# A change to a kernel

A Trainium2 kernel in raw Bass. Each change is traced through the code before it is run; then its result is given, and at the end why.

## The inputs

From the reference program:

~~~python
kernel_name = 'mk_adaln_d1_jaxref_r8_d2fa8e'
~~~

The reference program's inputs, by name, type and shape:

~~~text
L0_attn_x: float32 [2, 512, 256]
L0_attn_w_qkv: float32 [256, 768]
L0_attn_w_o: float32 [256, 256]
L0_attn_dw1: float32 [256, 1, 4, 128]
L0_attn_qkw: float32 [1, 4, 128, 4, 16]
L0_attn_dd_w: float32 [256, 1, 64]
L0_ffn_router_w: float32 [256, 8]
L0_ffn_gate_w: float32 [8, 256, 256]
L0_ffn_up_w: float32 [8, 256, 256]
L0_ffn_down_w: float32 [8, 256, 256]
L0_ffn_shared_gate_w: float32 [256, 256]
L0_ffn_shared_up_w: float32 [256, 256]
L0_ffn_shared_down_w: float32 [256, 256]
L0_c: float32 [2, 256]
L0_wmod: float32 [256, 1536]
~~~

## The kernel

This version passes the check below. Parts that the changes do not touch are left out, as marked.

~~~python
import concourse.bass as bass
from concourse import mybir
from contextlib import ExitStack, contextmanager
P = 128
F32 = mybir.dt.float32
BF16 = mybir.dt.bfloat16
ALU = mybir.AluOpType
ACT = mybir.ActivationFunctionType
AX = mybir.AxisListType
MASKED = 1e30
class Done:
    def __init__(self, sem):
        self.sem, self.base, self.n = sem, 0, 0
    def mark(self, ins, by=1):
        ins.then_inc(self.sem, by)
        self.n += by
        return self.base + self.n
    def now(self):
        return self.base + self.n
    def enter(self, var, per):
        saved = (self.base, self.n)
        self.base, self.n = self.base + self.n + var * per, 0
# ... lines 23 to 25 left out
        self.base, self.n = saved[0], saved[1] + times * per
def adaln_layer(nc, x, w_qkv, w_oT, dw1, qkw, dd_w, router_w, gate_w, up_w, down_w,
                shared_gate, shared_up, shared_down, cT, wmod, slots_in, slots_out, out):
    BT, D = x.shape
    B = cT.shape[1]
    T = BT // B
    NT = BT // P
    TI = T // P
    KT = D // P
    C, _, M4 = qkw.shape
    N = M4 // 4
    HD = D // N
    R = 2
    G = N // 4
    E = router_w.shape[1]
# ... lines 41 to 45 left out
    TRI = [P * (t * (t + 1) // 2) for t in range(TI + 1)]
    TRK = [P * (TI * s - s * (s - 1) // 2) for s in range(TI + 1)]
    assert D == 256 and N == 16 and C == 4 and TI == 4 and F == D and E == 8
    assert NSLOT * P >= BT + E * (P - 1) and NSLOT % 4 == 0
    with ExitStack() as ctx:
        def sb(name, shape, dt=F32):
            return ctx.enter_context(nc.sbuf_tensor(name, shape, dt))
        def sem(name):
            return ctx.enter_context(nc.semaphore(name))
        bank = [ctx.enter_context(nc.psum_tensor(f"bank{i}", [P, 512], F32)) for i in range(8)]
        xs = sb("xs", [P, NT, D])
# ... lines 57 to 62 stand in the diff
        mean_var = sb("mean_var", [P, NT, 2])
        nw = sb("nw", [P, 3, 64])
# ... lines 65 to 74 left out
        W = sb("W", [P, NT, C * M4])
        DD = sb("DD", [P, NT, 64])
# ... lines 77 to 82 left out
        V = part(NT, D)
# ... lines 84 to 89 left out
        QC = sb("QC", [P, G, T])
        KC = sb("KC", [P, G, T])
        HQ = sb("HQ", [P, R, TRI[TI]])
# ... lines 93 to 126 stand in the diff
        back = stackv[:, NT * D:2 * NT * D].rearrange("p (t d) -> p t d", d=D)
# ... lines 128 to 134 stand in the diff
        rone = sb("rone", [P, NT, E])
        rank = sb("rank", [P, NT, E])
        eio = sb("eio", [P, E])
        rw_s = sb("rw_s", [P, KT, E])
        before = sb("before", [P, P])
# ... lines 140 to 148 left out
        d_x, d_c, d_wm, d_w, d_out = (sem(n) for n in ("d_x", "d_c", "d_wm", "d_w", "d_out"))
        d_zero, d_gu, d_shared, d_scatter = sem("d_zero"), sem("d_gu"), sem("d_shared"), sem("d_scatter")
        d_slot = [sem(f"d_slot{i}") for i in range(RING)]
# ... lines 152 to 158 stand in the diff
        h_ready, hT_mm, hT_ready = sem("h_ready"), sem("hT_mm"), sem("hT_ready")
        dwh_mm, g_sq, g_arg, g_tanh, g_ready = (sem(n) for n in ("dwh_mm", "g_sq", "g_arg", "g_tanh", "g_ready"))
# ... lines 161 to 170 stand in the diff
        half_ready, one_ready, rank_mm, rows_scaled, route_ready, slot_known = (
            sem(n) for n in ("half_ready", "one_ready", "rank_mm", "rows_scaled", "route_ready", "slot_known"))
# ... lines 173 to 182 stand in the diff
                saved = done.enter(var, per)
                yield var
                done.leave(saved, times, per)
        def run_groups(fori, step, lag):
# ... lines 187 to 201 stand in the diff
            if e is None:
                w = base
# ... lines 204 to 220 left out
        def _(sp):
# ... lines 222 to 234 left out
            def load_expert(base, gate, up, down, landed):
                g, d = expert_weights(base)
                sp.dma_start(g[:, :, 0:F], gate.rearrange("(k p) n -> p k n", p=P)).then_inc(landed, 16)
                sp.dma_start(g[:, :, F:2 * F], up.rearrange("(k p) n -> p k n", p=P)).then_inc(landed, 16)
                sp.dma_start(d, down.rearrange("(k p) n -> p k n", p=P)).then_inc(landed, 16)
            sp.wait_ge(hh_mm, B * 16)
# ... lines 241 to 247 stand in the diff
            with sp.Fori(0, NSLOT // RING) as i:
                for r in range(RING):
                    sp.wait_ge(y_ready, i * RING + (r + 1))
                    sp.dma_start(slots_out[bass.ds(i * (RING * P) + r * P, P), :], slot_y[:, r, :]).then_inc(d_y[r], 16)
            for t in range(NT):
                sp.wait_ge(out_ready, t + 1)
                sp.dma_start(out[P * t:P * (t + 1), :], xs[:, t, :]).then_inc(d_out, 16)
            sp.wait_ge(d_out, 16 * NT)
        @block.gpsimd
# ... lines 257 to 262 stand in the diff
                pool.affine_select(out=m[:, :], in_=m[:, :], compare_op=ALU.not_equal, fill=1.0,
                                   base=0, pattern=[[-1, P]], channel_multiplier=1)
            pool.affine_select(out=mask_b[:, :], in_=mask_b[:, :], compare_op=ALU.is_ge, fill=MASKED,
                               base=0, pattern=[[-1, P]], channel_multiplier=1)
# ... lines 267 to 270 left out
            pool.affine_select(out=before[:, :], in_=before[:, :], compare_op=ALU.is_ge, fill=0.0,
                               base=-1, pattern=[[1, P]], channel_multiplier=-1)
            pool.affine_select(out=below[:, :, :], in_=below[:, :, :], compare_op=ALU.is_ge, fill=0.0,
                               base=-1, pattern=[[1, E], [-1, E]], channel_multiplier=0)
            pool.iota(start_of[:, :], pattern=[[P, NT]], base=0, channel_multiplier=0,
                      allow_small_or_imprecise_dtypes=True)
            pool.iota(slot_no[:, :], pattern=[[1, NSLOT]], base=0, channel_multiplier=0,
                      allow_small_or_imprecise_dtypes=True)
            pool.iota(eio[:, :], pattern=[[1, E]], base=0, channel_multiplier=0,
# ... lines 280 to 319 stand in the diff
                pool.indirect_dma_start(out=slots_in[:, :], out_offset=bass.IndirectOffsetOnAxis(ap=row_of[:, t:t + 1], axis=0),
# ... lines 321 to 330 left out
            for t in range(NT):
                pool.indirect_dma_start(out=back[:, t, :], out_offset=None, in_=slots_out[:, :],
# ... lines 333 to 339 stand in the diff
            act.sem_inc(proj_copied, C_E)
            act.wait_ge(d_c, 16)
            act.activation(c_e[:, 0, :], c_s[:, :], ACT.Exp, scale=-1.0).then_inc(c_exp, 1)
# ... lines 343 to 366 left out
            with act.Fori(0, B) as b:
# ... lines 368 to 376 left out
                for t in range(TI):
                    for r in range(R):
                        n = 4 * t + 2 * r
                        act.wait_ge(hh_mm, b * 16 + (n + 1))
# ... lines 381 to 414 stand in the diff
                        act.activation(X[:, r, 0:P * (t + 1)], bank[r][:, 0:P * (t + 1)], ACT.Copy).then_inc(hp_ready, 1)
                    act.wait_ge(oT_mm, b * TI + t + 1)
                    act.activation(hT[:, 0, :, :], bank[3][:, 0:D].rearrange("p (k t) -> p k t", k=KT), ACT.Copy).then_inc(oT_ready, 1)
# ... lines 418 to 423 left out
            def step(i, j, last):
                def slot_transposed(j):
                    act.wait_ge(xT_mm, i * RING + (j + 1))
                    act.wait_ge(gu_mm, i * RING + (NT + j - 1))
                    act.activation(slot_xT[:, j % 2, :, :], bank[6 + j % 2][:, 0:D].rearrange("p (k t) -> p k t", k=KT), ACT.Copy).then_inc(xT_ready, 1)
                def tanh(j):
                    act.wait_ge(gu_mm, i * RING + (NT + j + 1))
                    act.wait_ge(hm_ready, i * RING + (NT + j - 1 + C_E))
                    act.activation(Y[:, j % 2, 0:F], bank[j % 2][:, 0:F], ACT.Tanh, scale=0.5).then_inc(th_ready, 1)
                def hidden_transposed(j):
                    act.wait_ge(hmT_mm, i * RING + (NT + j + 1 + C_E))
                    act.wait_ge(dn_mm, i * RING + (NT + j - 1 + C_E))
                    act.activation(hT[:, j % 2, :, :], bank[2 + j % 2][:, 0:F].rearrange("p (k t) -> p k t", k=KT), ACT.Copy).then_inc(hmT_ready, 1)
                if j >= 0 and there(j, last):
                    slot_transposed(j)
                if there(j - 2, last):
                    hidden_transposed(j - 2)
                if there(j - 1, last):
                    tanh(j - 1)
            run_experts(act.Fori, step)
        @block.vector
        def _(dve):
            done = Done(dve_done)
# ... lines 447 to 454 stand in the diff
            dve.wait_ge(ones_ready, 1)
            dve.wait_ge(c_exp, 1)
            wait(done.mark(dve.tensor_scalar(c_e[:, 1, :], c_e[:, 0, :], 1.0, None, ALU.add)))
            wait(done.mark(dve.reciprocal(c_e[:, 2, :], c_e[:, 1, :])))
            wait(done.mark(dve.tensor_tensor(c_e[:, 0, :], c_e[:, 2, :], c_s[:, :], ALU.mult)))
            for i in range(KT * B):
                ins = dve.tensor_scalar(c_rows[i], ones[:, :], c_e[:, 0, i:i + 1], None, ALU.mult)
# ... lines 462 to 516 left out
            w1 = W[:, :, :].rearrange("p t (c i n) -> p (t c) i n", c=C, i=4)[:, :, 0:2, :]
            done.mark(dve.tensor_tensor(w1, w1, bc(rrms[:, :].rearrange("p (a i) -> p a i", i=2), 3, N), ALU.mult))
            for o in (0, 2 * N):
# ... lines 520 to 528 stand in the diff
                    tile = b * TI + t
                    w = weights_of(tile)
                    q3 = QK[:, tile, 0:D].rearrange("p (n h) -> p n h", n=N)
# ... lines 532 to 539 left out
                    for r in range(R):
                        ins = dve.tensor_tensor(stack[1][:, r * D:(r + 1) * D].rearrange("p (n h) -> p n h", n=N), q3, bc(w[:, 0, r, :], 2, HD), ALU.mult)
                    ins.then_inc(stack_ready, 1)
                    dve.tensor_copy(kc[:, :, 0, :], k3)
                    dve.tensor_tensor(kc[:, :, 1, :], k3, bc(DD[:, tile, N:2 * N], 2, HD), ALU.mult).then_inc(stack_ready, 1)
# ... lines 545 to 558 stand in the diff
                for s in range(TI):
                    for r in range(R):
# ... lines 561 to 642 stand in the diff
                modulated(rows[:, t, :], t, t // TI, 4, 3).then_inc(h2_ready, 1)
# ... lines 644 to 676 left out
            def step(i, j, last):
                def hidden(j):
                    p = j % 2
                    dve.wait_ge(th_ready, i * RING + (NT + j + 1))
                    wait(done.mark(dve.scalar_tensor_tensor(Y[:, p, 0:F], Y[:, p, 0:F], 1.0, bank[p][:, 0:F], ALU.add, ALU.mult)))
                    dve.wait_ge(hmT_mm, i * RING + (NT + j - 1 + C_E))
                    dve.scalar_tensor_tensor(X[:, p, 0:F], bank[p][:, F:2 * F], 0.5, Y[:, p, 0:F], ALU.mult, ALU.mult).then_inc(hm_ready, 1)
                def output(j):
                    y = bank[4 + j % 2][:, 0:D]
                    dve.wait_ge(dn_mm, i * RING + (NT + j + 1 + C_E))
                    if j < 0:
                        t = NT + j
                        dve.tensor_tensor(ou[:, t % 2, :], y, mod[:, t // TI, 5 * D:6 * D], ALU.mult).then_inc(dn_read, 1)
                        dve.wait_ge(dn_read, t + 1 + C_E)
                        v = done.mark(dve.tensor_tensor(xs[:, t, :], xs[:, t, :], ou[:, t % 2, :], ALU.add))
                        wait(v)
                    else:
                        r = j % RING
                        dve.wait_ge(d_y[r], (i + j // RING + 1) * 16)
                        dve.tensor_copy(slot_y[:, r, :], y).then_inc(dn_read, 1)
                        dve.wait_ge(dn_read, i * RING + (NT + j + 1 + C_E))
                        dve.sem_inc(y_ready, 1)
                if there(j - 1, last):
                    hidden(j - 1)
                if there(j - 3, last):
                    output(j - 3)
            def fori(lo, hi):
                return counted(done, dve.Fori(lo, hi), hi - lo, RING)
            run_experts(fori, step)
            for t in range(NT):
# ... lines 707 to 709 left out
                wait(done.mark(dve.tensor_tensor(ou[:, t % 2, :], back[:, t, :], mod[:, t // TI, 5 * D:6 * D], ALU.mult)))
                dve.tensor_tensor(xs[:, t, :], xs[:, t, :], ou[:, t % 2, :], ALU.add).then_inc(out_ready, 1)
# ... lines 712 to 718 stand in the diff
            pe.wait_ge(d_wm, 16 * KT)
            for b in range(B):
# ... lines 721 to 752 left out
            with pe.Fori(0, B) as b:
# ... lines 754 to 768 left out
                for t in range(TI):
                    for r in range(R):
                        for side in range(2):
                            n = 4 * t + 2 * r + side
                            bk = bank[n % 8]
# ... lines 774 to 776 left out
                            for k in range(KT):
                                if side == 0:
                                    mm = pe.matmul(bk[:, 0:P * (t + 1)], QW[:, r * KT + k, P * t:P * (t + 1)], KTr[:, k, 0:P * (t + 1)], start=(k == 0), stop=(k == KT - 1))
                                else:
                                    mm = pe.matmul(bk[:, 0:P * (TI - t)], KW[:, r * KT + k, P * t:P * (t + 1)], QT[:, k, P * t:T], start=(k == 0), stop=(k == KT - 1))
                            mm.then_inc(hh_mm, 1)
# ... lines 783 to 798 stand in the diff
                                off = TRK[s] + P * (t - s)
# ... lines 800 to 837 stand in the diff
                        mm.then_inc(hp_mm, 1)
# ... lines 839 to 847 stand in the diff
                    pe.wait_ge(oT_ready, tile + 1)
                    for k in range(KT):
                        mm = pe.matmul(bank[3][:, D:2 * D], hT[:, 0, k, :], woT_s[:, k, :], start=(k == 0), stop=(k == KT - 1))
# ... lines 851 to 963 left out
~~~

## The check

Each version is built for the chip and then run in the instruction-level simulator with its race detector on. The run must end, and the outputs must be finite and agree with the reference within bounds. A version can fail by a data race, a semaphore race, a deadlock, NaN or inf, wrong values, a read of memory that it has not written, or a refusal by the build. The simulator fills memory that was never written with NaN and refuses most reads of bytes that still belong to an earlier tile.

## Change 1, to the kernel above

~~~diff
--- before.py
+++ after.py
@@ -57,6 +57,7 @@
         mod = sb("mod", [P, B, 6 * D])
         ident = sb("ident", [P, P])
         ident_b = sb("ident_b", [P, P], BF16)
+        zero_b = sb("zero_b", [P, P], BF16)
         mask_b = sb("mask_b", [P, P], BF16)
         ones = sb("ones", [P, P])
         stats = sb("stats", [P, NT, 6])
@@ -93,34 +94,40 @@
         HK = sb("HK", [P, R, TRK[TI]])
         Hp = early[:, :].rearrange("p (r n) -> p r n", r=R)
         O = sb("O", [P, TI, D])
-        Bp = sb("Bp", [P, TI, N, N])
-        Vb = sb("Vb", [P, TI, D])
+        VK = sb("VK", [P, TI, N, 2, HD])
         QCg = sb("QCg", [P, T])
         KCg = sb("KCg", [P, T])
         Wq2 = sb("Wq2", [P, TI, R, 4])
-        Wp1 = sb("Wp1", [P, TI, R, 4])
         Wk2 = sb("Wk2", [P, TI, R, 4])
         DG = sb("DG", [P, 2, TI, R, 2, P])
-        VP = sb("VP", [P, 2, TI, 2, D])
+        late4 = sb("late4", [P, 4096])
+        Hk = late4[:, 0:R * TRK[TI]].rearrange("p (r n) -> p r n", r=R)
+        VW = DG[:, 0, :, :, :, :].rearrange("p s r j c -> p s r (j c)")
         X = sb("X", [P, 4, T])
+        Xf = X[:, :, :].rearrange("p a n -> p (a n)")
+        XH = [Xf[:, 0:TRI[TI]], late4[:, R * TRK[TI]:R * TRK[TI] + TRI[TI]]]
         Y = sb("Y", [P, 2, T])
+        YT = [Y[:, 1, 2 * P:3 * P], Y[:, 1, 0:2 * P], Xf[:, TRI[TI]:TRI[TI] + 3 * P], Y[:, 0, :]]
+        hT = sb("hT", [P, 2, KT, P])
+        ZT = [Y[:, 1, 3 * P:4 * P], late4[:, R * TRK[TI] + TRI[TI]:], Xf[:, TRI[TI] + 3 * P:TRI[TI] + 6 * P],
+              hT[:, :, :, :].rearrange("p a k t -> p (a k t)")]
         PT = sb("PT", [P, 2, T])
         rowmin = sb("rowmin", [P, 4])
         rowsum = sb("rowsum", [P, 4])
         rsum = sb("rsum", [P, 4])
+        w1r = sb("w1r", [P, TI, R])
         ou = sb("ou", [P, 2, D])
         c_rows = [Y[:, i // 2, D + P * (i % 2):D + P * (i % 2) + P] for i in range(KT * B)]
-        hT = sb("hT", [P, 2, KT, P])
+        RD = O[:, :, :].rearrange("p a (b c) -> p (a b) c", b=2)
         h = Y[:, :, 0:D]
         late = DG[:, 1, :, :, :, :].rearrange("p a b c d -> p (a b c d)")
         gl = late[:, 0:1024].rearrange("p (a n) -> p a n", a=2)
         gh = late[:, 1024:2048].rearrange("p (a c t) -> p a c t", a=2, c=C)
         wmod_s = [QC[:, :, :].rearrange("p a b -> p (a b)")[:, 0:6 * D],
                   KC[:, :, :].rearrange("p a b -> p (a b)")[:, 0:6 * D]]
-        stackv = VP[:, :, :, :, :].rearrange("p a b c d -> p (a b c d)")
+        stackv = late4
         stack = [stackv[:, 512 * i:512 * i + 512] for i in range(5)]
         sq = DG[:, 0, :, :, :, :].rearrange("p a b c d -> p (a b c d)")[:, 0:1024]
-        bt = DG[:, 1, :, :, :, :].rearrange("p a b c d -> p (a b c d)")[:, 0:512]
         shared_s = QC[:, :, :].rearrange("p a b -> p (a b)")[:, 0:EW]
         x2T = late.rearrange("p (k t) -> p k t", k=KT)
         rows = stackv[:, 0:NT * D].rearrange("p (t d) -> p t d", d=D)
@@ -128,7 +135,7 @@
         zeros = stackv[:, 3 * 1024:3 * 1024 + D]
         RING = 4
         slot_x = sq.rearrange("p (r d) -> p r d", r=RING)
-        slot_y = Bp[:, :, :, :].rearrange("p s m n -> p s (m n)")
+        slot_y = PT[:, :, :].rearrange("p a (b d) -> p (a b) d", d=D)
         slot_xT = O[:, 0:2, :].rearrange("p s (k t) -> p s k t", k=KT)
         rl = sb("rl", [P, NT, E])
         rbest = sb("rbest", [P, NT])
@@ -152,7 +159,7 @@
         d_y = [sem(f"d_y{i}") for i in range(RING)]
         d_back = [sem(f"d_back{i}") for i in range(NT)]
         dve_done, pool_done = sem("dve_done"), sem("pool_done")
-        dve_step, pe_step = sem("dve_step"), sem("pe_step")
+        dve_step, pe_step, pool_step = sem("dve_step"), sem("pe_step"), sem("pool_step")
         pool_ready, ones_ready = sem("pool_ready"), sem("ones_ready")
         c_exp, c_ready, mod_mm, mod_copied = (sem(n) for n in ("c_exp", "c_ready", "mod_mm", "mod_copied"))
         var_ready, root_ready = sem("var_ready"), sem("root_ready")
@@ -161,10 +168,12 @@
         proj_mm, proj_copied = sem("proj_mm"), sem("proj_copied")
         stack_ready, stack_mm, stack_act, stack_dve = (sem(n) for n in ("stack_ready", "stack_mm", "stack_act", "stack_dve"))
         hh_mm, hq_copied, hk_copied = sem("hh_mm"), sem("hq_copied"), sem("hk_copied")
-        rows_ready, wk2_ready, pair_ready = sem("rows_ready"), sem("wk2_ready"), sem("pair_ready")
+        rows_ready, w2_ready, pair_ready, vw_ready = sem("rows_ready"), sem("w2_ready"), sem("pair_ready"), sem("vw_ready")
+        clear_mm, sums_clear, term_ready, rsum_ready, w1r_ready, rd_ready, hk_added = (
+            sem(n) for n in ("clear_mm", "sums_clear", "term_ready", "rsum_ready", "w1r_ready", "rd_ready", "hk_added"))
         logit_mm, logit_read, prod_ready = sem("logit_mm"), sem("logit_read"), sem("prod_ready")
-        exp_done, prob_ready, hp_added = sem("exp_done"), sem("prob_ready"), sem("hp_added")
-        pt_mm, pt_ready, pv_mm, o_read = sem("pt_mm"), sem("pt_ready"), sem("pv_mm"), sem("o_read")
+        exp_done, hp_added = sem("exp_done"), sem("hp_added")
+        pt_mm, pt_ready, pv_mm = sem("pt_mm"), sem("pt_ready"), sem("pv_mm")
         hp_mm, hp_ready, hv_mm = sem("hp_mm"), sem("hp_ready"), sem("hv_mm")
         o_ready, oT_mm, oT_ready, ao_mm, x1_ready = (sem(n) for n in ("o_ready", "oT_mm", "oT_ready", "ao_mm", "x1_ready"))
         h2_ready, h2_mm, h2_T, r_mm, r_max = (sem(n) for n in ("h2_ready", "h2_mm", "h2_T", "r_mm", "r_max"))
@@ -173,10 +182,11 @@
         xT_mm, xT_ready, y_ready, zeros_ready = sem("xT_mm"), sem("xT_ready"), sem("y_ready"), sem("zeros_ready")
         gu_mm, th_ready, hm_ready, hmT_mm, hmT_ready, dn_mm, dn_read, out_ready = (
             sem(n) for n in ("gu_mm", "th_ready", "hm_ready", "hmT_mm", "hmT_ready", "dn_mm", "dn_read", "out_ready"))
-        C_LOGIT, C_PT, C_PV, C_EXP, C_HP, C_O, C_ONE, C_E = 4, 4, 16, 16, 16, 2, 1, 2
-        HEADS = 16
+        C_LOGIT, C_PT, C_HP, C_ONE, C_E, C_X1 = 16, 8, 8, 1, 2, 1
+        STEPS = 4 * TI
+        T_LAG = 6
         def at(k):
-            return (k % 8) // 2, k // 8 % 2, k % 2
+            return k % TI, k // TI % 4
         @contextmanager
         def counted(done, loop, times, per):
             with loop as var:
@@ -187,15 +197,18 @@
             for k in range(lag):
                 step(0, k, False)
             with fori(0, G - 1) as g:
-                for k in range(lag, HEADS + lag):
+                for k in range(lag, STEPS + lag):
                     step(g, k, False)
-            for k in range(lag, HEADS + lag):
+            for k in range(lag, STEPS + lag):
                 step(G - 1, k, True)
         def bc(ap, axis, n):
             a = ap.unsqueeze(axis)
             shape = list(a.shape)
             shape[axis] = n
             return a.broadcast_to(shape)
+        def weight(b, t, c, r, head):
+            flat = W[:, :, :].rearrange("p t w -> p (t w)")
+            return flat[:, bass.ds(b * (TI * C * M4) + head + (t * C * M4 + c * M4 + r * N), 1)]
         def weights_of(tile):
             return W[:, bass.ds(tile, 1), :].rearrange("p a (c i n) -> p (a c) i n", c=C, i=4)
         def expert_weights(base, e=None):
@@ -241,7 +254,7 @@
             sp.wait_ge(hk_copied, B * 8)
             for e in range(E):
                 load_expert(big[:, e * EW:(e + 1) * EW], gate_w[e], up_w[e], down_w[e], d_gu)
-            sp.wait_ge(pair_ready, B * G * 2 + C_ONE)
+            sp.wait_ge(pair_ready, B * G * 2 * TI + C_ONE)
             load_expert(shared_s, shared_gate, shared_up, shared_down, d_shared)
             for r in range(RING):
                 sp.sem_inc(d_y[r], 16)
@@ -257,6 +270,7 @@
         def _(pool):
             pool.memset(ident[:, :], 0.0)
             pool.memset(mask_b[:, :], 0.0)
+            pool.memset(zero_b[:, :], 0.0)
             pool.memset(ident_b[:, :], 0.0).then_inc(pool_done, 1)
             pool.wait_ge(pool_done, 1)
             for m in (ident, ident_b):
@@ -280,40 +294,68 @@
                       allow_small_or_imprecise_dtypes=True).then_inc(pool_ready, 1)
             pool.wait_ge(pool_ready, 1)
             pool.sem_inc(pair_ready, C_ONE)
+            pool.sem_inc(vw_ready, C_ONE)
             pool.wait_ge(d_zero, 16)
             with pool.Fori(0, B) as b:
-                with pool.Fori(0, G) as g:
-                    bg = b * G + g
-                    pool.wait_ge(stack_act, (b + 1) * 3 * TI)
-                    pool.wait_ge(stack_dve, (b + 1) * 2 * TI)
-                    for p in range(2):
-                        def copy_rows(dst, c, i):
-                            src = W[:, bass.ds(b * TI, TI), bass.ds(g * 4 + (c * M4 + i * N + 2 * p), N + 2)]
+                pool.wait_ge(stack_act, (b + 1) * 3 * TI)
+                pool.wait_ge(stack_dve, (b + 1) * 2 * TI)
+                def prepare(g, p, s, after=None):
+                    n = (b * G + g) * 2 + (p + 1)
+                    if after is None:
+                        pool.wait_ge(pair_ready, (n - 1) * TI + (s + C_ONE))
+                    else:
+                        pool.wait_ge(term_ready, after)
+                    if s == 0:
+                        pool.wait_ge(logit_read, (b * G + g) * STEPS + (8 * p + 8 - STEPS + C_LOGIT))
+                    pool.sem_inc(pool_step, 1)
+                    cols = slice(P * s, P * (s + 1))
+                    for dst, src in ((QCg, QC), (KCg, KC)):
+                        ins = pool.tensor_copy(dst[64 * p:64 * p + 64, cols], src[64 * p:64 * p + 64, bass.ds(g, 1), cols].rearrange("q a t -> q (a t)"))
+                    ins.then_inc(rows_ready, 1)
+                    pool.wait_ge(rows_ready, (n - 1) * TI + (s + 1))
+                    if s == 0:
+                        pool.sem_inc(pool_step, 1)
+                        for dst, c in ((Wq2, 0), (Wk2, 1)):
+                            src = W[:, bass.ds(b * TI, TI), bass.ds(g * 4 + (c * M4 + 2 * N + 2 * p), N + 2)]
                             for r in range(R):
-                                last = pool.tensor_copy(dst[:, :, r, 2 * p:2 * p + 2], src[:, :, r * N:r * N + 2])
-                            return last
-                        pool.wait_ge(pair_ready, bg * 2 + p + C_ONE)
-                        pool.wait_ge(exp_done, bg * HEADS + (8 * p + 8 - HEADS + C_EXP))
-                        pool.wait_ge(hp_added, bg * HEADS + (8 * p + 8 - HEADS + C_HP))
-                        pool.wait_ge(pv_mm, bg * HEADS + (8 * p + 8 - HEADS + C_PV))
-                        pool.tensor_copy(QCg[64 * p:64 * p + 64, :], QC[64 * p:64 * p + 64, g, :])
-                        pool.tensor_copy(KCg[64 * p:64 * p + 64, :], KC[64 * p:64 * p + 64, g, :]).then_inc(rows_ready, 1)
-                        pool.wait_ge(rows_ready, bg * 2 + p + 1)
-                        copy_rows(Wq2, 0, 2)
-                        copy_rows(Wp1, 2, 0)
-                        copy_rows(Wk2, 1, 2).then_inc(wk2_ready, 1)
-                        pool.wait_ge(wk2_ready, bg * 2 + p + 1)
-                        for s in range(TI):
-                            for r in range(R):
-                                pool.tensor_tensor(DG[:, p, s, r, :, :], bc(ident[:, :], 1, 2),
-                                                   bc(Wk2[:, s, r, 2 * p:2 * p + 2], 2, P), ALU.mult)
-                            for j in range(2):
-                                m = g * 4 + (2 * p + j)
-                                last = pool.tensor_tensor(
-                                    VP[:, p, s, j, :].rearrange("p (n h) -> p n h", n=N),
-                                    Vb[:, s, :].rearrange("p (n h) -> p n h", n=N),
-                                    bc(Bp[:, s, bass.ds(m, 1), :].rearrange("p a n -> p (a n)"), 2, HD), ALU.mult)
-                        last.then_inc(pair_ready, 1)
+                                ins = pool.tensor_copy(dst[:, :, r, 2 * p:2 * p + 2], src[:, :, r * N:r * N + 2])
+                        ins.then_inc(w2_ready, 1)
+                        pool.wait_ge(w2_ready, n)
+                    ins = pool.tensor_tensor(DG[:, p, s, :, :, :], bc(bc(ident[:, :], 1, 2), 1, R),
+                                             bc(Wk2[:, s, :, 2 * p:2 * p + 2], 3, P), ALU.mult)
+                    ins.then_inc(pair_ready, 1)
+                pool.wait_ge(vw_ready, b + C_ONE)
+                for s in range(TI):
+                    prepare(0, 0, s)
+                pool.wait_ge(x1_ready, b * TI + C_X1)
+                pool.sem_inc(pool_step, 1)
+                pool.memset(Hk[:, :, :], 0.0)
+                pool.memset(Hp[:, :, :], 0.0).then_inc(sums_clear, 1)
+                def step(g, k, last):
+                    def term(k):
+                        t, m = at(k)
+                        y = YT[t][:, 0:P * (t + 1)]
+                        pool.wait_ge(prod_ready, (b * G + g) * STEPS + (k + 1))
+                        pool.sem_inc(pool_step, 1)
+                        pool.tensor_tensor(y, y, ZT[t][:, 0:P * (t + 1)], ALU.add).then_inc(term_ready, 1)
+                    def preparations(k):
+                        after = (b * G + g) * STEPS + (k + 3 + 1)
+                        if k % 8 < TI:
+                            if k % STEPS < 8:
+                                prepare(g, 1, k % 8, after)
+                            elif not last:
+                                prepare(g + 1, 0, k % 8, after)
+                    if k < STEPS or not last:
+                        term(k)
+                    if k >= 3 and (k - 3 < STEPS):
+                        preparations(k - 3)
+                run_groups(pool.Fori, step, 3)
+                pool.wait_ge(logit_read, (b + 1) * G * STEPS - 8 + C_LOGIT)
+                for s in range(TI):
+                    for r in range(R):
+                        ins = pool.tensor_tensor(VW[:, s, r, :].rearrange("p (n h) -> p n h", n=N), VK[:, s, :, 0, :],
+                                                 bc(weights_of(b * TI + s)[:, 3, 2 + r, :], 2, HD), ALU.mult)
+                ins.then_inc(vw_ready, 1)
             pool.wait_ge(route_ready, 1)
             for t in range(NT):
                 pool.wait_ge(rows_scaled, t + 1)
@@ -333,7 +375,6 @@
                                         in_offset=bass.IndirectOffsetOnAxis(ap=row_of[:, t:t + 1], axis=0)).then_inc(d_back[t], 16)
         @block.scalar
         def _(act):
-            act.sem_inc(exp_done, C_EXP)
             act.sem_inc(pt_ready, C_E)
             act.sem_inc(hmT_ready, C_E)
             act.sem_inc(xT_ready, C_E)
@@ -381,34 +422,43 @@
                         act.activation(HQ[:, r, TRI[t]:TRI[t + 1]], bank[n % 8][:, 0:P * (t + 1)], ACT.Copy).then_inc(hq_copied, 1)
                 act.wait_ge(hq_copied, (b + 1) * 8)
                 def step(g, k, last):
-                    base = (b * G + g) * HEADS
+                    base = (b * G + g) * STEPS
                     def product(k):
-                        t, p, j = at(k)
+                        t, m = at(k)
                         if k % 8 == 0:
-                            act.wait_ge(pair_ready, (b * G + g) * 2 + (k // 8 + 1 + C_ONE))
-                        act.wait_ge(logit_read, base + (k - 1 + C_LOGIT))
-                        act.activation(Y[:, k % 2, 0:P * (t + 1)], HQ[:, 0, TRI[t]:TRI[t + 1]], ACT.Copy,
-                                       scale=Wq2[:, t, 0, 2 * p + j:2 * p + j + 1]).then_inc(prod_ready, 1)
+                            act.wait_ge(w2_ready, (b * G + g) * 2 + (k // 8 + 1))
+                        act.wait_ge(logit_read, base + (k - 3 + C_LOGIT))
+                        act.activation(YT[t][:, 0:P * (t + 1)], HQ[:, 0, TRI[t]:TRI[t + 1]], ACT.Copy, scale=Wq2[:, t, 0, m:m + 1])
+                        act.activation(ZT[t][:, 0:P * (t + 1)], HQ[:, 1, TRI[t]:TRI[t + 1]], ACT.Copy,
+                                       scale=Wq2[:, t, 1, m:m + 1]).then_inc(prod_ready, 1)
                     def exponential(k):
-                        t, p, j = at(k)
-                        xk = X[:, k % 4, 0:P * (t + 1)]
+                        t, m = at(k)
+                        x = XH[m % 2][:, TRI[t]:TRI[t + 1]]
                         act.wait_ge(logit_read, base + (k + 1 + C_LOGIT))
-                        act.activation(xk, xk, ACT.Exp, bias=rowmin[:, k % 4:k % 4 + 1], scale=-1.0,
-                                       accum_out=rowsum[:, k % 4:k % 4 + 1]).then_inc(exp_done, 1)
+                        act.activation(x, x, ACT.Exp, bias=rowmin[:, t:t + 1], scale=-1.0,
+                                       accum_out=rowsum[:, t:t + 1]).then_inc(exp_done, 1)
+                    def diagonal(k):
+                        t, m = at(k)
+                        act.wait_ge(rsum_ready, base + (k + 1))
+                        act.activation(RD[:, m % 2 * TI + t, :], ident[:, :], ACT.Copy, scale=rsum[:, t:t + 1]).then_inc(rd_ready, 1)
                     def transposed(k):
-                        t, p, j = at(k)
+                        s, m = at(k)
                         act.wait_ge(pt_mm, base + (k + 1 + C_PT))
-                        act.wait_ge(pv_mm, base + (k - 1 + C_PV))
-                        act.activation(PT[:, k % 2, 0:P * (t + 1)], bank[4 + k % 2][:, 0:P * (t + 1)], ACT.Copy).then_inc(pt_ready, 1)
+                        act.wait_ge(pv_mm, base + (k - 1 + C_E))
+                        act.wait_ge(hk_added, base + (k - 1 + C_HP))
+                        act.activation(PT[:, k % 2, 0:P * (TI - s)], bank[2 + k % 2][:, 0:P * (TI - s)], ACT.Copy).then_inc(pt_ready, 1)
                     if k == 0:
                         product(0)
-                    if k + 1 < HEADS or not last:
-                        product(k + 1)
-                    if k < HEADS or not last:
+                        product(1)
+                    if k >= 1 and (k - 1 < STEPS or not last):
+                        diagonal(k - 1)
+                    if k + 2 < STEPS or not last:
+                        product(k + 2)
+                    if k < STEPS or not last:
                         exponential(k)
-                    if k >= 2 and (k - 2 < HEADS or not last):
-                        transposed(k - 2)
-                run_groups(act.Fori, step, 2)
+                    if k >= T_LAG:
+                        transposed(k - T_LAG)
+                run_groups(act.Fori, step, T_LAG)
                 for t in range(TI):
                     for r in range(R):
                         act.wait_ge(hp_mm, b * 8 + (2 * t + r + 1))
@@ -447,8 +497,9 @@
             def wait(v):
                 dve.wait_ge(dve_done, v)
             dve.sem_inc(logit_read, C_LOGIT)
-            dve.sem_inc(o_read, C_O)
             dve.sem_inc(hp_added, C_HP)
+            dve.sem_inc(hk_added, C_HP)
+            dve.sem_inc(x1_ready, C_X1)
             dve.sem_inc(hm_ready, C_E)
             dve.sem_inc(dn_read, C_E)
             dve.memset(ones[:, :], 1.0).then_inc(ones_ready, 1)
@@ -520,9 +571,7 @@
                 v = done.mark(dve.tensor_scalar(DD[:, :, o:o + N], DD[:, :, o:o + N], 1.0, None, ALU.add))
             wait(v)
             dve.wait_ge(pool_ready, 1)
-            PER_G = HEADS * 2 + HEADS // 2 * 2
-            PER_TAIL = TI * 3
-            PER_B = TI * 3 + 1 + G * PER_G + PER_TAIL
+            PER_B = TI + TI * 3
             with dve.Fori(0, B) as b:
                 saved_b = done.enter(b, PER_B)
                 for t in range(TI):
@@ -545,14 +594,9 @@
                     for r in range(R):
                         ins = dve.tensor_tensor(stack[3][:, r * D:(r + 1) * D].rearrange("p (n h) -> p n h", n=N), k3, bc(w[:, 1, r, :], 2, HD), ALU.mult)
                     ins.then_inc(stack_ready, 1)
-                    for r in range(R):
-                        ins = dve.tensor_tensor(bt[:, r * D:(r + 1) * D].rearrange("p (m n) -> p m n", m=N),
-                                                bc(w[:, 3, r, :], 2, N), bc(w[:, 3, 2 + r, :], 1, N), ALU.mult)
-                    wait(done.mark(ins))
-                    flat = Bp[:, t, :, :].rearrange("p m n -> p (m n)")
-                    wait(done.mark(dve.tensor_tensor(flat, bt[:, 0:D], bt[:, D:2 * D], ALU.add)))
-                    dve.tensor_copy(Vb[:, t, :], V[:, tile, :])
-                    wait(done.mark(dve.tensor_tensor(flat[:, 0:N * N:N + 1], flat[:, 0:N * N:N + 1], DD[:, tile, 3 * N:4 * N], ALU.add)))
+                    v3 = V[:, tile, :].rearrange("p (n h) -> p n h", n=N)
+                    dve.tensor_copy(VK[:, t, :, 0, :], v3)
+                    done.mark(dve.tensor_tensor(VK[:, t, :, 1, :], v3, bc(DD[:, tile, 3 * N:4 * N], 2, HD), ALU.mult))
                     for i, dst in ((1, QW), (3, KW)):
                         dve.wait_ge(stack_mm, tile * 5 + i + 1)
                         dve.tensor_copy(dst[:, :, P * t:P * (t + 1)], bank[i][:, :].rearrange("p (a t) -> p a t", t=P)).then_inc(stack_dve, 1)
@@ -561,82 +605,80 @@
                         n = 4 * s + 2 * r + 1
                         dve.wait_ge(hh_mm, b * 16 + (n + 1))
                         dve.tensor_copy(HK[:, r, TRK[s]:TRK[s + 1]], bank[n % 8][:, 0:P * (TI - s)]).then_inc(hk_copied, 1)
-                for r in range(R):
-                    dve.memset(Hp[:, r, :], 0.0)
-                wait(done.mark(dve.memset(O[:, :, :], 0.0)))
                 dve.wait_ge(hq_copied, (b + 1) * 8)
                 dve.sem_inc(dve_step, 1)
                 def step(g, k, last):
-                    base = (b * G + g) * HEADS
-                    def query_term(k):
-                        t, p, j = at(k)
-                        yk = Y[:, k % 2, 0:P * (t + 1)]
-                        if k % 8 == 0:
-                            dve.wait_ge(pair_ready, (b * G + g) * 2 + (k // 8 + 1 + C_ONE))
-                        dve.wait_ge(prod_ready, base + (k + 1))
-                        return done.mark(dve.scalar_tensor_tensor(yk, HQ[:, 1, TRI[t]:TRI[t + 1]], Wq2[:, t, 1, 2 * p + j:2 * p + j + 1], yk, ALU.mult, ALU.add))
-                    def logits(k, term):
-                        t, p, j = at(k)
+                    base = (b * G + g) * STEPS
+                    def logits(k):
+                        t, m = at(k)
                         dve.wait_ge(logit_mm, base + (k + 1))
-                        dve.wait_ge(pt_mm, base + (k - 3 + C_PT))
-                        wait(term)
+                        dve.wait_ge(term_ready, base + (k + 1))
+                        dve.wait_ge(pt_mm, base + (k - 7 + C_PT))
+                        dve.wait_ge(hp_added, base + (k - 7 + C_HP))
                         dve.sem_inc(dve_step, 1)
-                        dve.tensor_tensor_reduce(out=X[:, k % 4, 0:P * (t + 1)], in0=bank[k % 4][:, 0:P * (t + 1)], in1=Y[:, k % 2, 0:P * (t + 1)],
+                        dve.tensor_tensor_reduce(out=XH[m % 2][:, TRI[t]:TRI[t + 1]], in0=bank[k % 2][:, 0:P * (t + 1)], in1=YT[t][:, 0:P * (t + 1)],
                                                  scale=1.0, scalar=3e38, op0=ALU.add, op1=ALU.min,
-                                                 accum_out=rowmin[:, k % 4:k % 4 + 1]).then_inc(logit_read, 1)
-                    def probabilities(k):
-                        t, p, j = at(k)
-                        xk = X[:, k % 4, 0:P * (t + 1)]
-                        dve.wait_ge(exp_done, base + (k + 1 + C_EXP))
-                        wait(done.mark(dve.reciprocal(rsum[:, k % 4:k % 4 + 1], rowsum[:, k % 4:k % 4 + 1])))
-                        dve.tensor_scalar(xk, xk, rsum[:, k % 4:k % 4 + 1], None, ALU.mult).then_inc(prob_ready, 1)
-                        dve.wait_ge(prob_ready, base + (k + 1))
-                        dve.wait_ge(hp_added, base + (k + C_HP))
+                                                 accum_out=rowmin[:, t:t + 1]).then_inc(logit_read, 1)
+                    def sum_inverted(k):
+                        t, m = at(k)
+                        dve.wait_ge(exp_done, base + (k + 1))
+                        dve.reciprocal(rsum[:, t:t + 1], rowsum[:, t:t + 1]).then_inc(rsum_ready, 1)
+                    def weights(k):
+                        t, m = at(k)
+                        dve.wait_ge(rsum_ready, base + (k + 1))
+                        dve.wait_ge(hp_added, base + (k - 3 + C_HP))
+                        head = g * 4 + (m + k // STEPS * 4)
+                        w = W[:, :, :].rearrange("p t w -> p (t w)")[:, bass.ds(b * (TI * C * M4) + head + (t * C * M4 + 2 * M4), 2 * N)]
+                        dve.tensor_scalar(w1r[:, t, :], w[:, 0:N + 1:N], rsum[:, t:t + 1], None, ALU.mult).then_inc(w1r_ready, 1)
+                    def query_sums(k):
+                        t, m = at(k)
+                        dve.wait_ge(w1r_ready, base + (k + 1))
+                        dve.wait_ge(hp_added, base + (k - 3 + C_HP))
                         for r in range(R):
                             hp = Hp[:, r, TRI[t]:TRI[t + 1]]
-                            ins = dve.scalar_tensor_tensor(hp, xk, Wp1[:, t, r, 2 * p + j:2 * p + j + 1], hp, ALU.mult, ALU.add)
+                            ins = dve.scalar_tensor_tensor(hp, XH[m % 2][:, TRI[t]:TRI[t + 1]], w1r[:, t, r:r + 1], hp, ALU.mult, ALU.add)
                         ins.then_inc(hp_added, 1)
-                    def outputs(u):
-                        t, p = u % TI, u // TI
-                        tile, n0 = b * TI + t, g * 4 + 2 * p
-                        bk = bank[6 + u % 2]
-                        dve.wait_ge(pv_mm, base + (2 * u + 2 + C_PV))
-                        v = done.mark(dve.tensor_tensor(O[:, t, :], bk[:, 0:D], O[:, t, :], ALU.add))
-                        dve.tensor_tensor(ou[:, u % 2, 0:2 * HD].rearrange("p (n h) -> p n h", n=2),
-                                          bk[:, D:D + 2 * HD].rearrange("p (n h) -> p n h", n=2),
-                                          bc(DD[:, tile, bass.ds(n0 + 2 * N, 2)], 2, HD), ALU.mult).then_inc(o_read, 1)
-                        wait(v)
-                        dve.wait_ge(o_read, (b * G + g) * 8 + (u + 1 + C_O))
-                        on = O[:, t, bass.ds(n0 * HD, 2 * HD)]
-                        done.mark(dve.tensor_tensor(on, on, ou[:, u % 2, 0:2 * HD], ALU.add))
-                    if k < HEADS or not last:
-                        term = query_term(k)
-                    if k >= 1 and (k - 1 < HEADS or not last):
-                        probabilities(k - 1)
-                    if k < HEADS or not last:
-                        logits(k, term)
-                    if k >= 6 and k % 2 == 0:
-                        outputs(k // 2 - 3)
-                def fori(lo, hi):
-                    return counted(done, dve.Fori(lo, hi), hi - lo, PER_G)
-                run_groups(fori, step, 6)
-                wait(done.now())
+                    def key_sums(k):
+                        s, m = at(k)
+                        dve.wait_ge(pt_ready, base + (k + 1 + C_E))
+                        dve.wait_ge(hk_added, base + (k - 3 + C_HP))
+                        for r in range(R):
+                            hk = Hk[:, r, TRK[s]:TRK[s + 1]]
+                            ins = dve.scalar_tensor_tensor(hk, PT[:, k % 2, 0:P * (TI - s)], weight(b, s, 3, r, g * 4 + (m + k // STEPS * 4)), hk, ALU.mult, ALU.add)
+                        ins.then_inc(hk_added, 1)
+                    if k >= 1 and (k - 1 < STEPS or not last):
+                        sum_inverted(k - 1)
+                    if k < STEPS or not last:
+                        logits(k)
+                    if k >= 1 and (k - 1 < STEPS or not last):
+                        if k == 1:
+                            dve.wait_ge(sums_clear, b + 1)
+                        weights(k - 1)
+                        query_sums(k - 1)
+                    if k >= T_LAG + 1:
+                        key_sums(k - T_LAG - 1)
+                run_groups(dve.Fori, step, T_LAG + 1)
                 for t in range(TI):
                     tile = b * TI + t
                     w = weights_of(tile)
+                    own = bank[4 + t][:, :].rearrange("p (n u h) -> p n u h", n=N, u=2)
+                    o3 = O[:, t, :].rearrange("p (n h) -> p n h", n=N)
                     dve.wait_ge(hv_mm, tile + 1)
+                    done.mark(dve.tensor_tensor(o3, own[:, :, 0, :], bc(DD[:, tile, 2 * N:3 * N], 2, HD), ALU.mult))
                     for r in range(R):
                         ins = dve.tensor_tensor(ou[:, r, :].rearrange("p (n h) -> p n h", n=N),
                                                 bank[2][:, r * D:(r + 1) * D].rearrange("p (n h) -> p n h", n=N),
                                                 bc(w[:, 2, 2 + r, :], 2, HD), ALU.mult)
                     wait(done.mark(ins))
-                    wait(done.mark(dve.tensor_tensor(O[:, t, :], O[:, t, :], ou[:, 0, :], ALU.add)))
-                    dve.tensor_tensor(O[:, t, :], O[:, t, :], ou[:, 1, :], ALU.add).then_inc(o_ready, 1)
+                    dve.tensor_tensor(o3, own[:, :, 1, :], o3, ALU.add).then_inc(o_ready, 1)
+                    dve.tensor_tensor(ou[:, 0, :], ou[:, 0, :], ou[:, 1, :], ALU.add).then_inc(o_ready, 1)
+                    dve.wait_ge(o_ready, tile * 3 + 2)
+                    dve.tensor_tensor(O[:, t, :], O[:, t, :], ou[:, 0, :], ALU.add).then_inc(o_ready, 1)
                     dve.wait_ge(ao_mm, tile + 1)
                     wait(done.mark(dve.tensor_tensor(ou[:, 0, :], bank[3][:, D:2 * D], mod[:, b, 2 * D:3 * D], ALU.mult)))
                     dve.tensor_tensor(xs[:, tile, :], xs[:, tile, :], ou[:, 0, :], ALU.add).then_inc(x1_ready, 1)
                 done.leave(saved_b, B, PER_B)
-            dve.wait_ge(x1_ready, NT)
+            dve.wait_ge(x1_ready, NT + C_X1)
             layernorm_stats()
             rsqrt(2, NT, rstd[:, :])
             for t in range(NT):
@@ -712,7 +754,7 @@
         @block.tensor
         def _(pe):
             pe.sem_inc(pt_mm, C_PT)
-            pe.sem_inc(pv_mm, C_PV)
+            pe.sem_inc(pv_mm, C_E)
             pe.sem_inc(hmT_mm, C_E)
             pe.sem_inc(dn_mm, C_E)
             pe.wait_ge(c_ready, 1)
@@ -783,16 +825,21 @@
                 pe.wait_ge(hq_copied, (b + 1) * 8)
                 pe.wait_ge(hk_copied, (b + 1) * 8)
                 pe.sem_inc(pe_step, 1)
+                for t in range(TI):
+                    for a in range(4):
+                        mm = pe.matmul(bank[4 + t][:, a * P:(a + 1) * P], zero_b[:, :], ident_b[:, :], start=(a == 0), stop=(a == 3), skip_group_check=True)
                 def step(g, k, last):
-                    base = (b * G + g) * HEADS
+                    base = (b * G + g) * STEPS
                     def logits(k):
-                        t, p, j = at(k)
-                        row = 32 * (2 * p + j)
-                        bk = bank[k % 4]
+                        t, m = at(k)
+                        row, p, j = 32 * m, m // 2, m % 2
+                        bk = bank[k % 2]
                         if k % 8 == 0:
-                            pe.wait_ge(pair_ready, (b * G + g) * 2 + (k // 8 + 1 + C_ONE))
-                        pe.wait_ge(logit_read, base + (k - 3 + C_LOGIT))
-                        pe.matmul(bk[:, 0:P * (t + 1)], QCg[row:row + 32, P * t:P * (t + 1)], KCg[row:row + 32, 0:P * (t + 1)],
+                            pe.wait_ge(pair_ready, (b * G + g) * (2 * TI) + ((k // 8 + 1) * TI + C_ONE))
+                        pe.wait_ge(logit_read, base + (k - 1 + C_LOGIT))
+                        pe.sem_inc(pe_step, 1)
+                        pe.matmul(bk[:, 0:P * (t + 1)], QCg[row:row + 32, P * t:P * (t + 1)],
+                                  KCg[row:row + 32, 0:P * (t + 1)],
                                   start=True, stop=False, tile_position=(row, 0))
                         for s in range(t + 1):
                             for r in range(R):
@@ -800,38 +847,36 @@
                                 pe.matmul(bk[:, s * P:(s + 1) * P], HK[:, r, off:off + P], DG[:, p, s, r, j, :], start=False, stop=False)
                         pe.matmul(bk[:, t * P:(t + 1) * P], ident_b[:, :], mask_b[:, :], start=False, stop=True).then_inc(logit_mm, 1)
                     def transposes(k):
-                        t, p, j = at(k)
-                        pe.wait_ge(prob_ready, base + (k + 1))
+                        s, m = at(k)
+                        pe.wait_ge(rd_ready, base + (k - s + TI))
                         pe.wait_ge(pt_ready, base + (k - 1 + C_E))
-                        for s in range(t + 1):
-                            mm = pe.transpose(bank[4 + k % 2][:, s * P:(s + 1) * P], X[:, k % 4, s * P:(s + 1) * P], ident[:, :])
+                        for t in range(s, TI):
+                            mm = pe.matmul(bank[2 + k % 2][:, (t - s) * P:(t - s + 1) * P], XH[m % 2][:, TRI[t] + s * P:TRI[t] + (s + 1) * P],
+                                           RD[:, m % 2 * TI + t, :], start=True, stop=True)
                         mm.then_inc(pt_mm, 1)
                     def values(k):
-                        t, p, j = at(k)
-                        u = k // 2
-                        bk = bank[6 + u % 2]
-                        if j == 0:
-                            pe.wait_ge(o_read, (b * G + g) * 8 + (u - 1 + C_O))
+                        s, m = at(k)
                         pe.wait_ge(pt_ready, base + (k + 1 + C_E))
-                        for s in range(t + 1):
-                            pe.matmul(bk[:, 0:D], PT[:, k % 2, s * P:(s + 1) * P], VP[:, p, s, j, :],
-                                      start=(j == 0 and s == 0), stop=(j == 1 and s == t), skip_group_check=True)
-                        for s in range(t + 1):
-                            mm = pe.matmul(bk[:, D + j * HD:D + (j + 1) * HD], PT[:, k % 2, s * P:(s + 1) * P], Vb[:, s, bass.ds((g * 4 + (2 * p + j)) * HD, HD)],
+                        head = g * 4 + (m + k // STEPS * 4)
+                        for t in range(s, TI):
+                            mm = pe.matmul(bank[4 + t][:, bass.ds(head * (2 * HD), 2 * HD)], PT[:, k % 2, (t - s) * P:(t - s + 1) * P],
+                                           VK[:, s, bass.ds(head, 1), :, :].rearrange("p a u h -> p (a u h)"),
                                            start=False, stop=(s == t), skip_group_check=True)
                         mm.then_inc(pv_mm, 1)
-                    if k < HEADS or not last:
+                    if k < STEPS or not last:
                         logits(k)
-                    if k >= 2 and (k - 2 < HEADS or not last):
-                        transposes(k - 2)
-                    if k >= 3:
-                        values(k - 3)
-                run_groups(pe.Fori, step, 3)
-                pe.wait_ge(hp_added, (b + 1) * G * HEADS + C_HP)
+                    if k >= T_LAG and (k - T_LAG < STEPS or not last):
+                        transposes(k - T_LAG)
+                    if k >= T_LAG + 1:
+                        values(k - T_LAG - 1)
+                run_groups(pe.Fori, step, T_LAG + 1)
+                pe.wait_ge(hp_added, (b + 1) * G * STEPS + C_HP)
+                pe.wait_ge(hk_added, (b + 1) * G * STEPS + C_HP)
+                pe.wait_ge(vw_ready, b + 1 + C_ONE)
                 for t in range(TI):
                     tile = b * TI + t
                     if t > 0:
-                        pe.wait_ge(x1_ready, tile)
+                        pe.wait_ge(x1_ready, tile + C_X1)
                     for r in range(R):
                         for s in range(t + 1):
                             mm = pe.transpose(bank[r][:, s * P:(s + 1) * P], Hp[:, r, TRI[t] + s * P:TRI[t] + (s + 1) * P], ident[:, :])
@@ -839,9 +884,15 @@
                     pe.wait_ge(hp_ready, b * 8 + (2 * t + 2))
                     for r in range(R):
                         for s in range(t + 1):
-                            mm = pe.matmul(bank[2][:, r * D:(r + 1) * D], X[:, r, s * P:(s + 1) * P], Vb[:, s, :], start=(s == 0), stop=(s == t))
+                            mm = pe.matmul(bank[2][:, r * D:(r + 1) * D], X[:, r, s * P:(s + 1) * P],
+                                           VK[:, s, :, 0, :], start=(s == 0), stop=(s == t))
+                    own = bank[4 + t][:, :].rearrange("p (n u h) -> p n u h", n=N, u=2)[:, :, 1, :]
+                    for r in range(R):
+                        for s in range(t + 1):
+                            off = TRK[s] + P * (t - s)
+                            mm = pe.matmul(own, Hk[:, r, off:off + P], VW[:, s, r, :], start=False, stop=(r == R - 1 and s == t), skip_group_check=True)
                     mm.then_inc(hv_mm, 1)
-                    pe.wait_ge(o_ready, tile + 1)
+                    pe.wait_ge(o_ready, (tile + 1) * 3)
                     for k in range(KT):
                         mm = pe.transpose(bank[3][:, k * P:(k + 1) * P], O[:, t, k * P:(k + 1) * P], ident[:, :])
                     mm.then_inc(oT_mm, 1)
~~~

### Trace

1. Hunks in order.
   - Buffers: `zero_b`, `VK`, `late4`, `w1r` arrive; `Bp`, `Vb`, `Wp1`, `VP` go. Views are `Hk`, `VW` on `DG[:,0]`, `XH`, `YT`, `ZT`, `RD` on `O`, `slot_y` on `PT`.
   - Semaphores and constants: `pool_step`, `w2_ready`, `vw_ready`, `term_ready`, `rsum_ready`, `w1r_ready`, `rd_ready`, `hk_added`; C_LOGIT 16, C_PT 8, C_HP 8, C_E 2, T_LAG 6, STEPS 16.
   - `at(k)` becomes (tile, head); `weight` is new; SP's `pair_ready` count changes.
   - Pool gets `prepare`, the clears, `term`, `VW`.
   - ScalarE gets two products, `diagonal`, `transposed` by key tile.
   - VectorE gets `VK`, `weights`, `query_sums`, `key_sums`, a new tail and PER_B.
   - TensorE clears banks 4..7, transposes through `RD`, and adds `Hk` by `VW`.

2. Do the views overlap? TRI[4] = TRK[4] = 1280. `late4`: `Hk` 0:2560, `XH[1]` 2560:3840, `ZT[1]` 3840:4096, which is 2P. `Xf`: `XH[0]` 0:1280, `YT[2]` 1280:1664, `ZT[2]` 1664:2048. `Y`: `YT[3]` is row 0; `YT[1]`, `YT[0]`, `ZT[0]` take 0:256, 256:384, 384:512 of row 1. `hT` has 512 for `ZT[3]`. `RD` is 8 x 128 in 1024 words. All disjoint. `VK` (8192 B) equals `Bp` plus `Vb`, `late4` equals `VP`, so growth is about 0.2 KiB.

3. Earlier owners of those bytes. `stack` uses 0:2560; pool waits for all stack copies before clearing `Hk`. `zeros` is 3072:3328, inside `XH[1]`; pool waits `d_zero` before the loop, and VectorE writes `XH[1]` only after `term_ready`, so that closes. `early` is defined in left-out lines. Old code cleared it after `hh_mm`, new code after the stack copies and `x1_ready`. SP loads `big` after `hh_mm`, which suggests that the hh operands lie there; the printed lines show no conflict.

4. Pool order. For (b,g,p), n-1 pairs precede with 4 increments each. `rows_ready` waits (n-1)*4+s+1, `pair_ready` (n-1)*4+s+1 with C_ONE; TensorE waits (bG+g)*8+(k//8+1)*4+1. At g=0, k=0 that is 5, at k=8 it is 9. SP waits B*G*8+1. With `after` set, `term_ready` is raised by an add queued behind the previous preparation, so it covers the pool's own writes. `prepare(g,1,0)` waits for all items of group g-1, and `prepare(g+1,0,0)` for items 0..7 of g: these cover the readers of those halves of `QCg`, `DG`, `Wq2`.

5. Are all preparations made? Pool lag 3: prologue terms 0..2, loop terms 3..18 with preparations 0..15, last group terms 3..15. Items 0..3 prepare p=1, items 8..11 prepare the next p=0, skipped when last. ScalarE needs `w2_ready` for product(8) at step 6 and product(16) at step 14; pool supplies them at steps 3 and 11. Those pool steps need products 3 and 11, issued at ScalarE steps 1 and 9. No cycle.

6. `YT` and `ZT` reuse: product(k) waits `logit_read` at k-3+16, so item k-4 was read, which required its `term_ready`. The bank in `logits` is k%2, and k-1+16 means item k-2 was read.

7. `XH` and `RD` reuse distance is 8. `logits(k)` waits `pt_mm` k-7+8, so transposes(k-8) is done. Tile t of a head is last read at s=t, the same item number. `hp_added` k-7+8 covers the VectorE read. `diagonal(k)` follows `rsum_ready`, hence `exp_done`, hence `logits(k)`, so `RD` closes too.

8. `rowmin`, `rowsum`, `rsum` have four columns. `sum_inverted(k-1)` precedes `logits(k)` and waits for exponential k-1, so `rowmin` of k-4 was consumed. `reciprocal(k)` waits exponential k; `diagonal(k-4)` lies ahead of it on ScalarE, whose queue the Trainium skill (PSUM page) calls strict FIFO. `w1r` is guarded by `w1r_ready` and `hp_added` k-3+8.

9. `transposes(k)` waits rd_ready k-s+4: for k=0, 4; for k=5, 8; for k=15, 16. At step 6 item 0 needs diagonal 3, issued at ScalarE step 4. `bank[2+k%2]` waits `pt_ready` for k-2. `PT` overwrite waits `pv_mm` and `hk_added` for item k-2. VectorE and TensorE lag 7, ScalarE lag 6: item k is copied at ScalarE step k+6 and consumed at step k+7. In the last group items 0..15 all complete.

10. Do accumulations in banks 4..7 lose bits? Four zero matmuls cover 512 columns, only a=0 with start. Later ones have start=False. The Trainium skill (PSUM page) says such a write adds where the bit is set. No further start hits these banks until the tail ends, and hh reads are closed by `hq_copied` and `hk_copied`. `zero_b` is set before `pool_done`, ahead of the identities.

11. Values. X^T times diag(1/sum) gives normalized P^T. u=0 gives PV for `DD` 2N:3N, u=1 gives P(V*`DD` 3N:4N), replacing the `Bp` diagonal. The rank part is sum over heads of P^T*w3[r], then times V*w3[2+r]: the old `Bp` product. `weight` offset is tile*C*M4+3*M4+r*N+head. `w[:,0:N+1:N]` picks columns 0 and 16 for `w1r`. For k>=16, k//STEPS*4 supplies the next group's heads.

12. VectorE counts: one mark per stack tile and three per tail tile; PER_B = TI+3*TI = 16 matches. `o_ready` rises three times per tile; waits 3*tile+2 and 3*(tile+1) agree. `x1_ready` starts at 1, and all shown waits add C_X1.

13. `VW` is written after `logit_read` reaches (b+1)*G*16-8+16, so all `DG[:,0]` readers are done. TensorE waits `vw_ready` b+2. In b=1, pool first waits for batch 1 stack copies, whose transposes are queued on TensorE behind the batch 0 `VW` reads. `sums_clear` is waited at k=1 before the first sum.

14. Operands: `own` is a 16x16 strided output with 256 moving columns, in one bank; `VK[:, s, :, 0, :]` is a strided moving operand. Element counts agree. VectorE tail operations take one PSUM input each, pool none. Whether the builder objects to differing dimension splits is not shown. Bank use at the tail is separated by `hp_mm`, `hp_ready`, `hv_mm`, `o_ready`, `oT_mm`, `oT_ready`, `ao_mm` and `x1_ready`.

15. No fault found. The riskiest access is `logits(k)` overwriting `XH` under TensorE's delayed transposes, closed by `dve.wait_ge(pt_mm, base + (k - 7 + C_PT))`. Remaining doubt: the unseen contents of `early` and the operand shapes of the `own` matmul. The forecast is a pass.

Verdict before the run: it passes the check (chance of passing: 83 in 100).

### Result

The version passed the check.

## Why change 1 passed

A near version failed with a data race:

~~~text
RaceCondition: Serialization hazard (Pool instruction with Q7 core 4 reading SBUF partitions 64-79 then Pool instruction with Q7 core 0 reading SBUF partitions 64-79): the earlier instruction is Pool instruction #42 and engine Pool is only synchronized with Pool instructions through #39 when the current instruction issues; two Q7 cores both reading, or both writing, the same 16 SBUF partitions at the same time can corrupt data and hang the Pool engine (seen on trn2 hardware). Make the Pool engine wait for the earlier instruction's completion before it issues the current one.
Earlier instruction:
[cut]
~~~

From that version to this one (the hunks that bear on the fault; 3 others are left out):

~~~diff
--- before.py
+++ after.py
@@ -295,10 +295,15 @@
             pool.wait_ge(pool_ready, 1)
             pool.sem_inc(pair_ready, C_ONE)
+            pool.sem_inc(vw_ready, C_ONE)
             pool.wait_ge(d_zero, 16)
             with pool.Fori(0, B) as b:
                 pool.wait_ge(stack_act, (b + 1) * 3 * TI)
                 pool.wait_ge(stack_dve, (b + 1) * 2 * TI)
-                def prepare(g, p, s):
+                def prepare(g, p, s, after=None):
                     n = (b * G + g) * 2 + (p + 1)
+                    if after is None:
+                        pool.wait_ge(pair_ready, (n - 1) * TI + (s + C_ONE))
+                    else:
+                        pool.wait_ge(term_ready, after)
                     if s == 0:
                         pool.wait_ge(logit_read, (b * G + g) * STEPS + (8 * p + 8 - STEPS + C_LOGIT))
@@ -319,6 +324,6 @@
                     ins = pool.tensor_tensor(DG[:, p, s, :, :, :], bc(bc(ident[:, :], 1, 2), 1, R),
                                              bc(Wk2[:, s, :, 2 * p:2 * p + 2], 3, P), ALU.mult)
-                    if s == TI - 1:
-                        ins.then_inc(pair_ready, 1)
+                    ins.then_inc(pair_ready, 1)
+                pool.wait_ge(vw_ready, b + C_ONE)
                 for s in range(TI):
                     prepare(0, 0, s)
@@ -335,9 +340,10 @@
                         pool.tensor_tensor(y, y, ZT[t][:, 0:P * (t + 1)], ALU.add).then_inc(term_ready, 1)
                     def preparations(k):
+                        after = (b * G + g) * STEPS + (k + 3 + 1)
                         if k % 8 < TI:
                             if k % STEPS < 8:
-                                prepare(g + k // STEPS, 1, k % 8)
+                                prepare(g, 1, k % 8, after)
                             elif not last:
-                                prepare(g + 1, 0, k % 8)
+                                prepare(g + 1, 0, k % 8, after)
                     if k < STEPS or not last:
                         term(k)
~~~

The easiest place to break was on Pool itself. `prepare(g, 1, k % 8, after)` copies `src[64 * p:64 * p + 64, ...]`, where `src` is `QC` and then `KC`. At p=1 the operand starts at partition 64, so core 0 handles 64-79. The preceding `term(k)` adds and `DG` products start at partition 0, so there core 4 handles 64-79.

The deciding rule comes from the message: two Q7 cores reading, or both writing, the same 16 partitions can corrupt data and hang Pool. The GPSIMD skill page adds that consecutive Pool instructions are no barrier between cores.

The near version had no wait on Pool's own latest work there. Its `logit_read` wait for (b,g)=(0,0), p=1, s=0 is 16, already met by `C_LOGIT`. Pool was synchronized only through #39 while #42 used core 4. The message does not name the operands; the likely pair is a start-0 term or product and the start-64 row copy.

Here `pool.wait_ge(term_ready, after)` has `after` = base + k + 4, which counts the term just issued in that step: 4 at step 3 of the first group. Each core works in order, so that term's completion on all cores also covers earlier products. Then `rows_ready` holds the `DG` product behind the copies. The p=0 copies start at partition 0 and keep the ordinary core map. The kernel before the change already followed start-0 products with start-64 copies, behind its wait on `pair_ready`; the change adds the terms and splits the preparation among them.

The trace in hindsight. The forecast was right. Step 4 came nearest: it noted that `term_ready` comes from an add queued behind the previous preparation. It closed only "the pool's own writes" and never tested two Q7 cores reading the same partitions under start-64 and start-0 operands, the hazard that the near version hit. Step 15 named `logits(k)` over `XH` as the riskiest access instead.

Step 14 is false: "VectorE tail operations take one PSUM input each". The `ou` plus `ou`, `O` plus `ou` and final `xs` adds take none; the others take one.

Step 3 rested on a guess about `early` and `big`. The pass settles, for the simulator, the doubts about `early` and about the shapes of the `own` matmul; the chip was not run.

To carry over. When a change interleaves Pool instructions whose operands start at partition 64 with others that start at 0, map the Q7 cores of each operand, reads included, and find the wait on the earlier Pool instruction's completion before each switch.
